# A change to a kernel

A Trainium2 kernel in raw Bass. Each change is traced through the code before it is run; then its result is given, and at the end why.

## The inputs

From the reference program:

~~~python
kernel_name = 'mk_adaln_ffn_d1_seqx_r2_bef02c'
_drawn_inputs = setup_inputs
def setup_inputs(seed: int=0):
    np.random.seed(seed)
    _w = jnp.asarray
    def _rec_inputs():
        import jax
        import jax.numpy as jnp
        _rk = jax.random.key(seed)
        x = -0.000125 + 0.9999 * jax.random.normal(jax.random.fold_in(_rk, 1), (8, 512, 2048), jnp.float32)
        _lenS = 512 - jax.random.randint(jax.random.fold_in(_rk, 7), (8,), 0, max(1, 512 // 4) + 1, jnp.int32)
        _lenS2 = 512 - jax.random.randint(jax.random.fold_in(_rk, 8), (8,), 0, max(1, 512 // 4) + 1, jnp.int32)
        itok_B_3_7 = jax.random.randint(jax.random.fold_in(_rk, 11), (8,), 3, 8, jnp.int32)
        return (x, itok_B_3_7)
    x, itok_B_3_7 = _rec_inputs()
    def _L0_cond_setup():
        import jax, jax.numpy as jnp
        import numpy as np
        RANK = 16
        ALPHA = 16.0
        SCALING = ALPHA / RANK
        N_ADAPTERS = 8
        IN_F = 2048
        OUT_F = 2048
        BATCH = 4
        SEQ = 1024
        key = jax.random.key(seed)
        kx, ka, kb, ki = jax.random.split(key, 4)
        x = jax.random.normal(kx, (BATCH, SEQ, IN_F), dtype=jnp.float32)
        A = jax.random.normal(ka, (N_ADAPTERS, OUT_F, RANK), dtype=jnp.float32) * 0.02
        B = jax.random.normal(kb, (N_ADAPTERS, RANK, IN_F), dtype=jnp.float32) * 0.02
        adapter_ids = jax.random.randint(ki, (BATCH,), 0, N_ADAPTERS, dtype=jnp.int32)
        return {'x': x, 'A': A, 'B': B, 'adapter_ids': adapter_ids}
    _L0_cond_all = _L0_cond_setup()
    _L0_cond_in = {k: v for k, v in _L0_cond_all.items() if k in ('A', 'B')}
    del _L0_cond_all
    def _L0_ffn_setup():
        import jax, jax.numpy as jnp
        import numpy as np
        TOP_K = 2
        SCALING = 32.0 / 64.0
        key = jax.random.key(seed)
        ks = jax.random.split(key, 6)
        Bsz, S, Din, Dout, R, E = (4, 1024, 2048, 2048, 64, 16)
        x = jax.random.normal(ks[0], (Bsz, S, Din), dtype=jnp.float32)
        base_w = jax.random.normal(ks[1], (Dout, Din), dtype=jnp.float32) * 0.02
        base_b = jax.random.normal(ks[2], (Dout,), dtype=jnp.float32) * 0.02
        A = jax.random.normal(ks[3], (R, Din), dtype=jnp.float32) * (1.0 / np.sqrt(Din))
        B = jax.random.normal(ks[4], (E, Dout, R), dtype=jnp.float32) * 0.02
        router_w = jax.random.normal(ks[5], (E, Din), dtype=jnp.float32) * 0.02
        return {'x': x, 'base_w': base_w, 'base_b': base_b, 'A': A, 'B': B, 'router_w': router_w}
    _L0_ffn_all = _L0_ffn_setup()
    _L0_ffn_in = {k: v for k, v in _L0_ffn_all.items() if k in ('base_w', 'base_b', 'A', 'B', 'router_w')}
    del _L0_ffn_all
    return {'x': x, 'itok_B_3_7': itok_B_3_7, 'L0_cond_A': _L0_cond_in['A'], 'L0_cond_B': _L0_cond_in['B'], 'L0_ffn_base_w': _L0_ffn_in['base_w'], 'L0_ffn_base_b': _L0_ffn_in['base_b'], 'L0_ffn_A': _L0_ffn_in['A'], 'L0_ffn_B': _L0_ffn_in['B'], 'L0_ffn_router_w': _L0_ffn_in['router_w']}
def setup_inputs(seed=0):
    import zlib
    import numpy as np
    out = dict(_drawn_inputs(seed))
    spreads = {}
    factors = {'L0_ffn_base_b': 2.768, 'L0_ffn_A': 8.0, 'L0_ffn_B': 8.0, 'L0_ffn_router_w': 8.0}
    for name, (base, spread) in spreads.items():
        noise = np.random.default_rng([zlib.crc32(name.encode()), seed]).standard_normal(out[name].shape)
        drawn = base * np.exp(spread * noise) if base else spread * noise
        out[name] = jnp.asarray(drawn.astype(out[name].dtype))
    for name, factor in factors.items():
        out[name] = (out[name] * factor).astype(out[name].dtype)
    return out
~~~

## The kernel

This version passes the check below. Parts that the changes do not touch are left out, as marked.

~~~python
from contextlib import ExitStack
import concourse.bass as bass
from concourse import mybir
F32 = mybir.dt.float32
F32R = mybir.dt.float32r
I32 = mybir.dt.int32
U32 = mybir.dt.uint32
ALU = mybir.AluOpType
ACT = mybir.ActivationFunctionType
AX = mybir.AxisListType
P = 128
BANK = 512
RING = 8
XRING = 8
def adaln_ffn(nc, x, itok, cond_A, cond_B, base_w, base_b, ffn_A, ffn_B, router_w, out):
    NB, T, D = x.shape
    NAD, _, RK = cond_A.shape
    E, O, R = ffn_B.shape
    NT = T // P
    NC = D // BANK
    KD = D // P
    KC = KD // NC
    OC = O // BANK
    EH = E // 2
    NP = E // 2
    MT = OC * NT
    assert T == BANK and NB * RK == P and NAD * RK == P and 2 * R == P and EH * RK == P and D == O
    W_GROUPS = O // (NT * P)
    PIECES = 2 * W_GROUPS
    NW = PIECES * KD
    TB_R, TB = 2 * RK, 3 * RK
    SQ = 32
    RS = (R + E + SQ - 1) // SQ
    NQ = P // SQ
    BK = 2 * RK
    ET = BANK // P
    EG = 4
    GROUPS = E // EG * OC
    PER_C = E // EG
    WB = 4
    WN = BANK // 2
# ... lines 42 to 50 left out
    with ExitStack() as ctx:
        def sb(name, shape, dt=F32):
            return ctx.enter_context(nc.sbuf_tensor(name, shape, dt))
        def sem(name):
            return ctx.enter_context(nc.semaphore(name))
        def f32(ap):
            return ap.bitcast(F32)
        g_dram = nc.dram_tensor("g_hilo", (2, P, O), F32, kind="Internal").ap()
# ... lines 59 to 62 left out
        with (nc.sbuf_tensor("early", [P, 2, RING, WN], F32) as early,
              nc.sbuf_tensor("early_u", [P, 2, 2, EG, ET * R], F32) as early_u):
# ... lines 65 to 71 left out
        xT = sb("xT", [P, XRING, T])
# ... lines 73 to 76 left out
        bxp = tmp[:, 0, :]
        bx = sb("bx", [P, T])
        ident = sb("ident", [P, P])
        spread = sb("spread", [P, 2, P], F32R)
# ... lines 81 to 87 left out
        ssum = sb("ssum", [P, NT])
        rs = sb("rs", [P, NT])
        top = sb("top", [P, NT, 8])
        xh = xT[:, :, :].rearrange("p a (h m) -> p (a h) m", h=2)
        sel = xT[:, 0, 0:NT * 2 * E].rearrange("p (t k e) -> p t k e", t=NT, k=2)
        comb = xT[:, 1, 0:NT * E].rearrange("p (t e) -> p t e", t=NT)
        wt2 = xT[:, 1, 128:128 + 2 * NT].rearrange("p (t k) -> p t k", t=NT)
        topf = xT[:, 1, 256:256 + 2 * NT].rearrange("p (t k) -> p t k", t=NT)
        topi = xT[:, 1, 384:384 + 8 * NT].bitcast(U32).rearrange("p (t k) -> p t k", t=NT)
        combk = xT[:, 2:4, :].rearrange("p a (t e k) -> p (a t) e k", e=E, k=RK)
        flat = bexpT[:, :, :, :].rearrange("p c a o -> p (c a o)")
        def carve(at, n):
            return flat[:, at:at + n]
        conda_q = carve(0, D).rearrange("p (n f) -> p n f", n=NAD)
# ... lines 102 to 111 left out
        BR = O // P
# ... lines 113 to 116 left out
        ps = ctx.enter_context(nc.psum_tensor("ps", [P, 8, BANK], F32))
        HB, ACC, MISC, BXB = 2, 4, 6, 7
# ... lines 119 to 135 left out
        s_xe, s_bxq = sem("x_transposed"), sem("bx_products")
        s_bxhi, s_bxlo = sem("bx_partial_hi"), sem("bx_partial_lo")
        s_bxp, s_lg, s_rep, s_bx = sem("bx_partial"), sem("logits"), sem("bx_spread"), sem("bx_copied")
        s_lm, s_exp, s_comb, s_ct = sem("logits_minus_max"), sem("exp"), sem("comb"), sem("comb_transposed")
# ... lines 140 to 145 left out
        DVE_PER_FRONT = 17
        def need(eng, s, v):
            if v > 0:
                eng.wait_ge(s, v)
        class Batch:
            def __init__(self, n):
                self.n, self.half, self.q = n, n // 2, n % 2
        def batches(step):
            for n in range(NB):
                step(Batch(n), Batch(n + 1) if n + 1 < NB else None)
        def is_last(f):
            return f.n + 1 >= NB
        X_AT = {82 + 3 * j // 2: j for j in range(KD)}
        BX_AFTER = {90: 4, 101: 8}
        SLOT_AT = {103: 8, 106: 9, 109: 10, 112: 11, 115: 12, 119: 13, 123: 14}
        SLOT_LAG = 4
        GA_AFTER, SEL_AFTER = 42, 62
        BT_AT, FA_AT, GA_AT, SEL_AT = 24, 36, 56, 72
        H_AFTER = 122
        E_AT = {30: 0, 50: 1, 62: 2, 74: 3, 82: 4, 88: 5, 92: 6, 99: 7, 107: 8, 116: 9}
        E_LATE = {0: 10, 1: 11, 2: 12, 3: 13, 5: 14, 6: 15}
        E_SLOT = (0, 1, 2, 4, 3, 0, 1, 2, 0, 1, 3, 4, 5, 6, 0, 1)
        E_LOAD_AT = {31: 3, 32: 4, 51: 5, 62: 6, 63: 7, 89: 8, 93: 9, 102: 10, 103: 11, 106: 12, 110: 13, 117: 14, 120: 15}
        PIECE_AT, X0_AT = {26: 5, 51: 6, 64: 7}, 32
        GLO_AT = 40
        XRES_AT, XQ_AT = {81: 0, 97: 1, 112: 2, 119: 3}, 108
        EB = 0
        WIDE_FROM = 2 * NT
        def e_bank(g):
            return EB if g >= len(E_AT) or g % 2 else HB
        def e_where(g):
            return g // PER_C, g % 2, g // 2 % 2
        def e_users(g):
            return [k for k in range(g) if E_SLOT[k] == E_SLOT[g]]
# ... lines 180 to 191 left out
        def load_small(eng, qs):
            for q in qs:
                eng.dma_start(ffna_q[q * SQ:(q + 1) * SQ, 0:R // SQ, :], ffna_v[q]).then_inc(s_small, 16)
                eng.dma_start(ffna_q[q * SQ:q * SQ + E, R // SQ, :], router_w[:, q * BANK:(q + 1) * BANK])\
                   .then_inc(s_small, 16)
        def load_cond_b(eng, qs):
            for q in qs:
                eng.dma_start(condb_q[q * SQ:(q + 1) * SQ], condb_v[q]).then_inc(s_condb, 16)
        T_FIRST = {m: (2 * m, 2 * m + 1) for m in range(8)}
        T_AHEAD = {12: (0,), 13: (1,), 14: (2,), 15: (3, 4)}
        T_AT = {0: (5, 6), 1: (7,), 4: (8, 9), 5: (10, 11), 6: (12, 13), 7: (14, 15)}
        REFILL_AT = {4: 0, 8: 1}
        def bx_before(m):
            return {4: range(0, KD), 8: range(KD, 2 * KD)}.get(m, ())
        def ring_place(f, j):
            return (j + KD // 2) % KD if f.n > 1 else j
        H_LO_AT = 1
        BXP_AT = 8
        SPREAD_AT, MAX_AT, EXP_AT, TOP_AT, COMB_AT, COMBK_AT = 9, 9, 9, 10, 11, 12
        REP_AT, CT_AT = 10, 13
        UP_AT = {13: 0, 14: 1}
        def load_xquad(eng, b, g, qs):
            for q in qs:
                eng.dma_start(xquad[q * SQ:(q + 1) * SQ, g], x_q[b, g, q]).then_inc(s_xquad[g], 16)
        def load_x0(eng, qs):
            for q in qs:
                eng.dma_start(xquad0[q * SQ:(q + 1) * SQ], x_0[q]).then_inc(s_x0[q // 2], 16)
        def load_w(eng, n, qs):
            need(eng, s_wt, (n - WB + 1) * KD)
            for q in qs:
                eng.dma_start(w_in[n % WB][q * SQ:(q + 1) * SQ], w_q[n, q]).then_inc(s_load[q // 2][n % WB], 16)
        def load_xres(eng, b, c):
            eng.dma_start(xres[:, :, c * BANK:(c + 1) * BANK],
                          x_v[b, :, :, c * BANK:(c + 1) * BANK]).then_inc(s_xres[c], 16)
        def load_first_xres(eng, k, h):
            eng.wait_ge(s_wt, (5 + k % 2) * KD)
            half = slice(h * (P // 2), (h + 1) * (P // 2))
            ts, cols = slice(k % 2 * 2, k % 2 * 2 + 2), slice(k // 2 * 2 * BANK, (k // 2 + 1) * 2 * BANK)
            eng.dma_start(xres[half, ts, cols], x_v[0, half, ts, cols]).then_inc(s_xres[k], 16)
        def xquad_free(eng, f, g):
            eng.wait_ge(s_xe, (2 * f.n + g + 1) * KD)
        def load_cond_a(eng, h):
            half = slice(h * (P // 2), (h + 1) * (P // 2))
            eng.dma_start(conda_q[half], condA_q[half]).then_inc(s_conda, 16)
        def tile_bank(n, m):
            return (ACC, ACC + 1)[m % 2] if n * MT + m < WIDE_FROM else (ACC, ACC + 1, EB, EB + 1)[m % 4]
        def adapter(eng, b):
            return eng.value_load(tok[0:1, b:b + 1], min_val=0, max_val=NAD - 1)
        block = ctx.enter_context(nc.Block())
        @block.sync
        def _(sp):
            def store_g(g):
                sp.wait_ge(s_glo, g + 1)
                sp.dma_start(g_dram[:, :, g * BANK:(g + 1) * BANK].rearrange("l p o -> p l o"),
                             g_out[g]).then_inc(s_gst[g], 16)
# ... lines 247 to 305 left out
            def step(b, f):
                for c in range(OC):
                    if f is None and c == OC - 1:
                        for t in range(NT):
                            sp.wait_ge(s_out, b.n * MT + NT * c + t + 1)
                            sp.dma_start(out_v[b.n, :, t, c * BANK:(c + 1) * BANK],
                                         xres[:, t, c * BANK:(c + 1) * BANK]).then_inc(s_store[c], 16)
                        continue
                    if f is not None and c < 2 and not is_last(f):
                        xquad_free(sp, f, c)
                        load_xquad(sp, f.n + 1, c, range(0, NQ // 2))
                    sp.wait_ge(s_out, b.n * MT + NT * (c + 1))
                    sp.dma_start(out_v[b.n, :, :, c * BANK:(c + 1) * BANK],
                                 xres[:, :, c * BANK:(c + 1) * BANK]).then_inc(s_store[c], 16)
                    if f is None:
                        continue
                    load_gm(f.n, c)
                    if c > 0:
                        reload(b, f, c - 1)
                if f is not None:
                    reload(b, f, OC - 1)
            def reload(b, f, c):
                sp.wait_ge(s_store[c], b.n * 16 + 16)
                load_xres(sp, f.n, c)
# ... lines 330 to 333 left out
        def _(pool):
            pool.memset(ffna_q[:, R // SQ, :], 0.0).then_inc(s_const, 1)
            pool.wait_ge(s_const, 1)
            pool.memset(ident[:, :], 0.0).then_inc(s_idn, 1)
            pool.wait_ge(s_idn, 1)
            pool.affine_select(out=ident[:, :], in_=ident[:, :], compare_op=ALU.not_equal, fill=1.0, base=0,
                               pattern=[[-1, P]], channel_multiplier=1).then_inc(s_idn, 1)
            fills = [(f32(gm_r[64:P, :]), 0.0), (table[:, :, :], 0.0), (f32(sbx_r[64:P, :, :]), 1.0)]
            pool.wait_ge(s_idn, 2)
            for n, (where, value) in enumerate(fills):
                pool.memset(where, value).then_inc(s_const, 1)
                pool.wait_ge(s_const, n + 2)
            pool.iota(iota_e[:, :], [[1, E]], base=0, channel_multiplier=0,
                      allow_small_or_imprecise_dtypes=True).then_inc(s_iota, 1)
            pool.wait_ge(s_iota, 1)
            pool.wait_ge(s_tok, 16)
            ids = [adapter(pool, b) for b in range(NB)]
            pool.wait_ge(s_bias, 16)
            pool.tensor_copy(bias_n[:, 1, :].bitcast(F32R), bias_n[:, 0, :]).then_inc(s_biashi, 1)
            pool.wait_ge(s_biashi, 1)
            pool.tensor_tensor(bias_n[:, 2, :].bitcast(F32R), bias_n[:, 0, :], bias_n[:, 1, :], ALU.subtract)\
                .then_inc(s_biaslo, 1)
            pool.wait_ge(s_bT, KC)
            pool.wait_ge(s_biaslo, 1)
            for b in range(NB):
                pool.tensor_copy(bT[:, :, b // 2, b % 2 * RK:(b % 2 + 1) * RK],
                                 bT_all[:, :, bass.ds(ids[b], 1), :].rearrange("p j n k -> p j (n k)"))\
                    .then_inc(s_bsel, 1)
            def front(f):
                pool.wait_ge(s_table, 4)
                need(pool, s_h, (f.n - 1) * 2 * OC)
                need(pool, s_lg, f.n - 1)
                pool.tensor_copy(cur[:, f.q, :], table[:, f.n, :]).then_inc(s_cur, 1)
                pool.wait_ge(s_cur, f.n + 1)
                pool.wait_ge(s_sbhi, f.n + 1)
                pool.tensor_tensor(sbx_r[32:64, f.q, :], bx[32:64, :], f32(sbx_r[32:64, f.q, :]), ALU.subtract)\
                    .then_inc(s_sblo, 1)
                pool.wait_ge(s_sblo, f.n + 1)
                if f.n == 0:
                    pool.wait_ge(s_ef, max(g for g in range(GROUPS) if E_SLOT[g] == 2) + 1)
                for h in range(2):
                    pool.wait_ge(s_uhi, f.n * 2 + h + 1)
                    pool.tensor_tensor(u_r[:, f.q, 1, h, :], tmp[:, h, :], f32(u_r[:, f.q, 0, h, :]),
                                       ALU.subtract).then_inc(s_ulo, 1)
            pool.wait_ge(s_biaslo, 1)
            front(Batch(0))
            def step(b, f):
                if f is not None:
                    front(f)
            batches(step)
        @block.scalar
        def _(act):
            def copy(dst, src):
                return act.activation(dst, src, ACT.Copy)
# ... lines 388 to 402 left out
            def copy_experts(g):
                act.wait_ge(s_ef, g + 1)
                for at, there, count in ((0, s_a, NB), (0, s_bT, KC), (1, s_fat, 2), (1, s_sm, 1),
                                         (2, s_xe, 2 * KD)):
                    if g == PER_C * at:
                        act.wait_ge(there, count)
                c, q, i = e_where(g)
                src = ps[:, e_bank(g):e_bank(g) + 2, :].rearrange("p b o -> p (b o)")\
                    .rearrange("p (a h m) -> p a m h", a=EG, h=2)
                dst = bexpT[q * R:(q + 1) * R, c, i * EG:(i + 1) * EG, :].rearrange("r a (m h l) -> r l a m h", h=2, l=2)
                for l in range(2):
                    ins = copy(dst[:, l], src[l * R:(l + 1) * R])
                ins.then_inc(s_ec, 1)
            def last_g_hi():
                g = W_GROUPS - 1
                act.wait_ge(s_wmm, NW)
                act.wait_ge(s_ulo, 2)
                copy(g_out[g][:, 0, :].bitcast(F32R), ps[:, ACC + g % 2, :]).then_inc(s_ghi, 1)
            def h_hi(b, c):
                for h in range(2):
                    act.wait_ge(s_h, (b.n * OC + c) * 2 + h + 1)
                    if h == 0:
                        need(act, s_acc, (b.n * OC + c - 1) * NT)
                    copy(h_r[:, c % 2, 0, h, :], ps[:, HB + h, :]).then_inc(s_hhi, 1)
            def slot(f, m, refill=True):
                if refill and m in REFILL_AT and not is_last(f):
                    xquad_free(act, f, REFILL_AT[m])
                    load_xquad(act, f.n + 1, REFILL_AT[m], range(NQ // 2, NQ))
                if m == BXP_AT:
                    act.wait_ge(s_bxq, (f.n + 1) * 2 * KD)
                    if f.n < 2:
                        act.wait_ge(s_gst[2 * f.n + 1], 16)
                    need(act, s_ulo, f.n * 2)
                    copy(bxp, ps[:, BXB, :]).then_inc(s_bxp, 1)
                    need(act, s_rep, f.n)
                    copy(bxs_r[:, 0, :], ps[:, BXB, :]).then_inc(s_bxhi, 1)
                if m == EXP_AT:
                    act.wait_ge(s_lm, f.n + 1)
                    act.activation(ex[:, :, :], ex[:, :, :], ACT.Exp).then_inc(s_exp, 1)
                if m == REP_AT:
                    act.wait_ge(s_rep, f.n + 1)
                    need(act, s_up, f.n * 2)
                    need(act, s_sblo, f.n)
                    copy(bx[:, :], ps[:, BXB, :]).then_inc(s_bx, 1)
                    act.wait_ge(s_bx, f.n + 1)
                    need(act, s_acc, (f.n - 1) * MT)
                    copy(sbx_r[0:64, f.q, :], bx[0:64, :]).then_inc(s_sbhi, 1)
                if m == COMBK_AT:
                    act.wait_ge(s_comb, f.n + 1)
                    for a in range(2):
                        copy(combk[:, 2 * a:2 * a + 2].rearrange("p t e k -> p (t e) k"),
                             comb[:, 2 * a:2 * a + 2].rearrange("p t e -> p (t e)").unsqueeze(2)
                             .to_broadcast([P, 2 * E, RK])).then_inc(s_combk, 1)
                if m in UP_AT:
                    h = UP_AT[m]
                    act.wait_ge(s_up, f.n * 2 + h + 1)
                    if f.n == 1:
                        act.wait_ge(s_ef, GROUPS)
                    copy(u_r[:, f.q, 0, h, :], tmp[:, h, :]).then_inc(s_uhi, 1)
            first = Batch(0)
            for n in range(NW):
# ... lines 464 to 474 left out
                if n in E_AT:
                    copy_experts(E_AT[n])
                if n in SLOT_AT:
                    if SLOT_AT[n] in UP_AT:
                        act.wait_ge(s_gst[2], 16)
                    slot(first, SLOT_AT[n], False)
            act.wait_ge(s_wmm, NW)
            h_hi(first, 0)
            last_g_hi()
            act.wait_ge(s_wt, NW)
            load_xquad(act, 1, 1, (2, 3))
            def step(b, f):
                for c in range(OC):
                    for t in range(NT):
                        if t == H_LO_AT:
                            if c < OC - 1:
                                h_hi(b, c + 1)
                            elif f is not None:
                                h_hi(f, 0)
                        if b.n == 0 and c * NT + t in E_LATE:
                            copy_experts(E_LATE[c * NT + t])
                        if f is not None:
                            slot(f, c * NT + t)
            batches(step)
        @block.vector
        def _(dve):
# ... lines 501 to 511 left out
            def take_a():
                dve.wait_ge(s_conda, 32)
                for b in range(NB):
                    dve.tensor_copy(a_t[:, :, b * RK:(b + 1) * RK],
                                    conda_q[:, bass.ds(ids[b], 1), :].rearrange("p n (r k) -> p (n r) k", k=RK))\
                       .then_inc(s_a, 1)
            def ffna_transposes():
                dve.wait_ge(s_small, 2 * NQ * 16)
                by_r = ffna_q.rearrange("p t (l r) -> p r t l", l=SQ)
                to_r = ffnaT.rearrange("p r (t l) -> p r t l", l=SQ)
                for h in range(2):
                    part = slice(h * KD // 2, (h + 1) * KD // 2)
                    dve.transpose(to_r[:, part], by_r[:, part]).then_inc(s_fat, 1)
# ... lines 525 to 534 left out
            def b_transposes():
                dve.wait_ge(s_condb, 16 * NQ)
                for i in range(KC):
                    dve.transpose(bT_all[:, 4 * i:4 * i + 4, :, :].rearrange("p j n k -> p j (n k)")
                                  .rearrange("p j (t l) -> p j t l", l=SQ),
                                  condb_q[:, :, i * P:(i + 1) * P].rearrange("p t (j l) -> p j t l", l=SQ))\
                       .then_inc(s_bT, 1)
# ... lines 542 to 557 left out
            def take_g(g):
                dve.wait_ge(s_wmm, (g + 1) * 2 * KD)
                if g >= 2:
                    dve.wait_ge(s_gst[g - 2], 16)
                dve.tensor_copy(g_out[g][:, 0, :].bitcast(F32R), ps[:, ACC + g % 2, :]).then_inc(s_ghi, 1)
                g_lo(g)
            def g_lo(g):
                dve.wait_ge(s_ghi, g + 1)
                dve.tensor_tensor(g_out[g][:, 1, :].bitcast(F32R), ps[:, ACC + g % 2, :], g_out[g][:, 0, :],
                                  ALU.subtract).then_inc(s_glo, 1)
            def h_lo(b, c):
                for h in range(2):
                    dve.wait_ge(s_hhi, (b.n * OC + c) * 2 + h + 1)
                    dve.tensor_tensor(h_r[:, c % 2, 1, h, :], ps[:, HB + h, :], f32(h_r[:, c % 2, 0, h, :]),
                                      ALU.subtract).then_inc(s_hlo, 1)
            def x_transpose(f, k):
                g, j = k // KD, k % KD
                place = ring_place(f, j)
                cols = slice(j * SQ, (j + 1) * SQ)
                if f.n == 0:
                    src = xquad0[:, g * KD // 2:(g + 1) * KD // 2, cols]
                    if k == 0:
                        for half in range(2):
                            dve.wait_ge(s_x0[half], NQ // 2 * 16)
                else:
                    src = xquad[:, g, :, cols]
                    if j == 0:
                        dve.wait_ge(s_xquad[g], f.n * NQ * 16)
                if g == 0 and place == 0:
                    need(dve, s_ct, f.n * 2)
                if f.n < 2 and g == 0 and j in (KD // 2, 3 * KD // 4):
                    dve.wait_ge(s_ef, [e for e in range(GROUPS) if E_SLOT[e] == j // 4 + 1][f.n] + 1)
                need(dve, s_bxq, f.n * 2 * KD + (0 if f.n == 2 and g == 0 else k - KD + 1))
                dve.transpose(xh[:, place, :].rearrange("p (t l) -> p t l", l=SQ), src).then_inc(s_xe, 1)
            def slot(f, m, x_too=True):
                base = f.n * DVE_PER_FRONT
                at = {MAX_AT: 0, TOP_AT: 1, COMB_AT: 10}.get(m, 0)
                count = [at]
                def link(ins):
                    count[0] += 1
                    return ins.then_inc(s_dve, 1)
                def after(n=None):
                    dve.wait_ge(s_dve, base + (count[0] if n is None else n))
                def wide(ap):
                    return ap.unsqueeze(2).to_broadcast([P, NT, E])
                for j in (T_FIRST if f.n == 1 else T_AT).get(m, ()) if x_too else ():
                    x_transpose(f, 2 * j)
                    x_transpose(f, 2 * j + 1)
                if m == MAX_AT:
                    dve.wait_ge(s_bxp, f.n + 1)
                    dve.wait_ge(s_bxhi, f.n + 1)
                    dve.tensor_tensor(bxs_r[:, 1, :], bxp, f32(bxs_r[:, 0, :]), ALU.subtract).then_inc(s_bxlo, 1)
                    dve.wait_ge(s_lg, f.n + 1)
                    lg = ps[:, MISC, 0:NT * E].rearrange("p (t e) -> p t e", t=NT)
                    link(dve.tensor_reduce(mx[:, :], lg, AX.X, ALU.max))
                    after()
                    dve.tensor_tensor(ex[:, :, :], lg, wide(mx[:, :]), ALU.subtract).then_inc(s_lm, 1)
                if m == TOP_AT:
                    dve.wait_ge(s_exp, f.n + 1)
                    link(dve.tensor_reduce(ssum[:, :], ex[:, :, :], AX.X, ALU.add))
                    after()
# ... lines 619 to 630 left out
                            link(ins)
                    link(dve.scalar_tensor_tensor(out=rs[:, :], in0=top[:, :, 0], scalar=1e-6, in1=top[:, :, 1],
                                                  op0=ALU.add, op1=ALU.add))
                if m == COMB_AT:
                    after()
                    link(dve.reciprocal(ssum[:, :], rs[:, :]))
                    link(dve.tensor_copy(topf[:, :, :], topi[:, :, 0:2]))
# ... lines 638 to 645 left out
                        link(dve.tensor_tensor(sel[:, :, k, :], sel[:, :, k, :], wide(wt2[:, :, k]), ALU.mult))
                    after()
                    dve.tensor_tensor(comb[:, :, :], sel[:, :, 0, :], sel[:, :, 1, :], ALU.add).then_inc(s_comb, 1)
                if m in UP_AT:
                    h = UP_AT[m]
                    dve.wait_ge(s_ct, f.n * 2 + h + 1)
                    dve.wait_ge(s_bx, f.n + 1)
                    need(dve, s_ulo, f.n * 2 - 2 + h + 1)
# ... lines 654 to 656 left out
            for n in range(NW):
# ... lines 658 to 674 left out
                if n >= GLO_AT and n % (2 * KD) == GLO_AT % (2 * KD):
                    take_g(n // (2 * KD) - 1)
                if n - SLOT_LAG in SLOT_AT:
                    slot(first, SLOT_AT[n - SLOT_LAG], False)
            h_lo(first, 0)
            g_lo(W_GROUPS - 1)
            def step(b, f):
                for c in range(OC):
                    for t in range(NT):
                        m = c * NT + t
                        if t == H_LO_AT:
                            if c < OC - 1:
                                h_lo(b, c + 1)
                            elif f is not None:
                                h_lo(f, 0)
                        if f is not None and m == MT - 1:
                            slot(f, m)
                        dve.wait_ge(s_acc, b.n * MT + m + 1)
                        if b.n == 0 and m % 2 == 0:
                            dve.wait_ge(s_xres[c // 2 * 2 + t // 2], 32)
                        elif t == 0:
                            dve.wait_ge(s_xres[c], b.n * 16 + 32)
                        xs = xres[:, t, c * BANK:(c + 1) * BANK]
                        dve.tensor_tensor(xs, ps[:, tile_bank(b.n, m), :], xs, ALU.add).then_inc(s_out, 1)
                        if f is not None and m < MT - 1:
                            slot(f, m)
                        if b.n + 2 < NB:
                            for j in T_AHEAD.get(m, ()):
                                x_transpose(Batch(b.n + 2), 2 * j)
                                x_transpose(Batch(b.n + 2), 2 * j + 1)
            batches(step)
        @block.tensor
        def _(pe):
            pe.wait_ge(s_idn, 2)
            def flip(bank, at, src, n=P):
                return pe.transpose(ps[:, bank, at:at + n], src, ident[0:n, 0:n])
            def w_product(n):
# ... lines 712 to 719 left out
            def expert_flips(g):
                pe.wait_ge(s_ein[E_SLOT[g]], 32 * (len(e_users(g)) + 1))
                need(pe, s_ec, g - 1 if g < len(E_AT) else g)
                for k in range(2 * EG):
                    ins = flip(e_bank(g) + k // 4, k % 4 * P, e_in[E_SLOT[g]][:, k // 2, k % 2 * P:(k % 2 + 1) * P])
                ins.then_inc(s_ef, 1)
            def ga_products():
                pe.wait_ge(s_fat, 2)
                for s in range(KD):
                    ins = pe.matmul(ps[0:R + E, MISC, 0:P], ffnaT[:, s, 0:R + E], a_t[:, s, :], start=(s == 0),
                                    stop=(s == KD - 1))
                ins.then_inc(s_sm, 1)
            def sel_products():
                pe.wait_ge(s_grs, 1)
                for b in range(NB):
                    ins = pe.matmul(ps[:, MISC, P + b * E:P + (b + 1) * E], grT[:, b].rearrange("e g k -> e (g k)"),
                                    ident[0:E, 0:E], start=True, stop=True)
                ins.then_inc(s_sel, 1)
            def h_products(b, c):
                pe.wait_ge(s_cur, b.n + 1)
                if b.n == 0:
                    pe.wait_ge(s_ec, max(PER_C * (c + 1), len(E_AT) - 1))
                for h in range(2):
                    need(pe, s_hlo, (b.n * OC + c - 1) * 2 + h + 1)
                    for j in range(4):
                        ins = pe.matmul(ps[32 * j:32 * j + 32, HB + h, :], cur[:, b.q, 0:2 * RK],
                                        bexpT[:, c, 4 * h + j, :], start=True, stop=True)
                    ins.then_inc(s_h, 1)
            def tile_products(b, c, t):
                m = c * NT + t
                acc = ps[:, tile_bank(b.n, m), :]
                if b.n == 0 and m == 0:
                    pe.wait_ge(s_biasrow, 32)
                if m == 0:
                    pe.wait_ge(s_ulo, b.n * 2 + 2)
                    pe.wait_ge(s_sblo, b.n + 1)
                if t == 0:
                    pe.wait_ge(s_gm[c], b.n * 64 + 64)
                    pe.wait_ge(s_hlo, (b.n * OC + c) * 2 + 2)
                if b.n == 0 and m == 1:
                    pe.wait_ge(s_glo, W_GROUPS)
                if b.n * MT + m < WIDE_FROM + 2:
                    need(pe, s_out, b.n * MT + m - 1)
                else:
                    pe.wait_ge(s_out, b.n * MT + m - 3)
                if b.n == 0 and m == WIDE_FROM + 2:
                    pe.wait_ge(s_ec, GROUPS)
                tok_t = slice(t * P, (t + 1) * P)
                for h in range(2):
                    hi, lo = h_r[:, c % 2, 0, h, :], h_r[:, c % 2, 1, h, :]
                    pe.matmul(acc, u_r[:, b.q, 0, h, tok_t], hi, start=(h == 0), stop=False)
                    pe.matmul(acc, u_r[:, b.q, 0, h, tok_t], lo, start=False, stop=False)
                    pe.matmul(acc, u_r[:, b.q, 1, h, tok_t], hi, start=False, stop=False)
                pe.matmul(acc, sbx_r[:, b.q, tok_t], gm_r[:, c * BANK:(c + 1) * BANK], start=False, stop=True)\
                  .then_inc(s_acc, 1)
            def bx_products(f, m):
                for k in bx_before(m):
                    g, j = k // KD, k % KD
                    if k == 0:
                        need(pe, s_up, f.n * 2)
                        pe.wait_ge(s_bsel, NB)
                    pe.wait_ge(s_xe, f.n * 2 * KD + k + 1)
                    at = j % NQ * SQ
                    pe.matmul(ps[at:at + BK, BXB, g * (T // 2):(g + 1) * (T // 2)], bT[:, j, f.half, :],
                              xh[:, ring_place(f, j), :], start=(j < NQ), stop=(j >= KD - NQ)).then_inc(s_bxq, 1)
            def slot(f, m):
                if m == SPREAD_AT:
                    pe.wait_ge(s_bxp, f.n + 1)
                    pe.wait_ge(s_cur, f.n + 1)
                    for t in range(NT):
                        ins = pe.matmul(ps[:, MISC, t * E:(t + 1) * E], bxp[:, t * P:(t + 1) * P],
                                        cur[:, f.q, TB_R:TB_R + E], start=True, stop=True)
                    ins.then_inc(s_lg, 1)
                if m == REP_AT:
                    pe.wait_ge(s_bxhi, f.n + 1)
                    pe.wait_ge(s_bxlo, f.n + 1)
                    pe.matmul(ps[:, BXB, :], spread[:, f.q, :], bxs_r[:, 0, :], start=True, stop=False)
                    pe.matmul(ps[:, BXB, :], spread[:, f.q, :], bxs_r[:, 1, :], start=False, stop=True)\
                      .then_inc(s_rep, 1)
                if m == CT_AT:
                    pe.wait_ge(s_combk, f.n * 2 + 2)
                    for h in range(2):
                        if h == 1:
                            pe.wait_ge(s_bx, f.n + 1)
                        for t in range(NT):
                            w = combk[:, t, h * EH:(h + 1) * EH, :].rearrange("p e k -> p (e k)")
                            ins = flip((MISC, BXB)[h], t * P, w)
                        ins.then_inc(s_ct, 1)
# ... lines 808 to 823 left out
            def step(b, f):
                for c in range(OC):
                    if c < OC - 1:
                        h_products(b, c + 1)
                    elif f is not None:
                        h_products(f, 0)
                    for t in range(NT):
                        if f is not None:
                            bx_products(f, c * NT + t)
                        tile_products(b, c, t)
                        if b.n == 0 and c * NT + t in E_LATE:
                            expert_flips(E_LATE[c * NT + t])
                        if f is not None:
                            slot(f, c * NT + t)
            batches(step)
_INS = ["x", "itok_B_3_7", "L0_cond_A", "L0_cond_B", "L0_ffn_base_w", "L0_ffn_base_b", "L0_ffn_A", "L0_ffn_B",
        "L0_ffn_router_w"]
def kernel(**inputs):
# ... lines 842 to 846 left out
    for name in _INS:
        a = np.ascontiguousarray(inputs[name])
        arrays[f"in_{name}"] = a
        args.append(nc.dram_tensor(f"in_{name}", a.shape, mybir.dt.from_np(a.dtype), kind="ExternalInput").ap())
    shape = inputs["x"].shape
    args.append(nc.dram_tensor("out_0", shape, F32, kind="ExternalOutput").ap())
# ... lines 853 to 856 left out
~~~

## The check

Each version is built for the chip and then run in the instruction-level simulator with its race detector on. The run must end, and the outputs must be finite and agree with the reference within bounds. A version can fail by a data race, a semaphore race, a deadlock, NaN or inf, wrong values, a read of memory that it has not written, or a refusal by the build. The simulator fills memory that was never written with NaN and refuses most reads of bytes that still belong to an earlier tile.

## Change 1, to the kernel above

~~~diff
--- before.py
+++ after.py
@@ -1,3 +1,4 @@
+from collections import namedtuple
 from contextlib import ExitStack
 import concourse.bass as bass
 from concourse import mybir
@@ -88,13 +89,14 @@
         ssum = sb("ssum", [P, NT])
         rs = sb("rs", [P, NT])
         top = sb("top", [P, NT, 8])
+        router = sb("router", [P, 4, T])
         xh = xT[:, :, :].rearrange("p a (h m) -> p (a h) m", h=2)
-        sel = xT[:, 0, 0:NT * 2 * E].rearrange("p (t k e) -> p t k e", t=NT, k=2)
-        comb = xT[:, 1, 0:NT * E].rearrange("p (t e) -> p t e", t=NT)
-        wt2 = xT[:, 1, 128:128 + 2 * NT].rearrange("p (t k) -> p t k", t=NT)
-        topf = xT[:, 1, 256:256 + 2 * NT].rearrange("p (t k) -> p t k", t=NT)
-        topi = xT[:, 1, 384:384 + 8 * NT].bitcast(U32).rearrange("p (t k) -> p t k", t=NT)
-        combk = xT[:, 2:4, :].rearrange("p a (t e k) -> p (a t) e k", e=E, k=RK)
+        sel = router[:, 0, 0:NT * 2 * E].rearrange("p (t k e) -> p t k e", t=NT, k=2)
+        comb = router[:, 1, 0:NT * E].rearrange("p (t e) -> p t e", t=NT)
+        wt2 = router[:, 1, 128:128 + 2 * NT].rearrange("p (t k) -> p t k", t=NT)
+        topf = router[:, 1, 256:256 + 2 * NT].rearrange("p (t k) -> p t k", t=NT)
+        topi = router[:, 1, 384:384 + 8 * NT].bitcast(U32).rearrange("p (t k) -> p t k", t=NT)
+        combk = router[:, 2:4, :].rearrange("p a (t e k) -> p (a t) e k", e=E, k=RK)
         flat = bexpT[:, :, :, :].rearrange("p c a o -> p (c a o)")
         def carve(at, n):
             return flat[:, at:at + n]
@@ -156,7 +158,7 @@
         def is_last(f):
             return f.n + 1 >= NB
         X_AT = {82 + 3 * j // 2: j for j in range(KD)}
-        BX_AFTER = {90: 4, 101: 8}
+        BX_AFTER = {90: (0, KD), 101: (KD, 2 * KD)}
         SLOT_AT = {103: 8, 106: 9, 109: 10, 112: 11, 115: 12, 119: 13, 123: 14}
         SLOT_LAG = 4
         GA_AFTER, SEL_AFTER = 42, 62
@@ -197,19 +199,39 @@
         def load_cond_b(eng, qs):
             for q in qs:
                 eng.dma_start(condb_q[q * SQ:(q + 1) * SQ], condb_v[q]).then_inc(s_condb, 16)
-        T_FIRST = {m: (2 * m, 2 * m + 1) for m in range(8)}
-        T_AHEAD = {12: (0,), 13: (1,), 14: (2,), 15: (3, 4)}
-        T_AT = {0: (5, 6), 1: (7,), 4: (8, 9), 5: (10, 11), 6: (12, 13), 7: (14, 15)}
-        REFILL_AT = {4: 0, 8: 1}
-        def bx_before(m):
-            return {4: range(0, KD), 8: range(KD, 2 * KD)}.get(m, ())
-        def ring_place(f, j):
-            return (j + KD // 2) % KD if f.n > 1 else j
+        AHEAD_AT, LATE_AT = 10, MT // 4
+        X_GROUPS = (11, 22)
+        FIRST_GROUPS = (8, 22)
+        def x_transposes(b, m):
+            if b == 0:
+                first = [(1, k) for k in range(4 * m, 4 * m + 4) if m < 8]
+                return first + [(2, k) for k in range(4 * (m - AHEAD_AT), 4 * (m - AHEAD_AT) + 4) if m >= AHEAD_AT]
+            if m < LATE_AT:
+                return [(b + 1, 2 * KD - 2 * LATE_AT + 2 * m + i) for i in range(2)]
+            return [(b + 2, 2 * (m - LATE_AT) + i) for i in range(2)]
+        def bx_groups(b, m):
+            if b == 0 and m in (4, 8):
+                return [(1, (0, KD) if m == 4 else (KD, 2 * KD))]
+            ahead, now = FIRST_GROUPS if b == 0 else X_GROUPS, FIRST_GROUPS if b == 1 else X_GROUPS
+            if m == 12:
+                return [(b + 2, (0, ahead[0]))]
+            if b > 0 and m == 0:
+                return [(b + 1, (now[0], now[1]))]
+            if b > 0 and m == 4:
+                return [(b + 1, (now[1], 2 * KD))]
+            return []
+        def refills(b, m):
+            if b == 0:
+                return {4: [(2, 0)], 8: [(2, 1)]}.get(m, [])
+            return {0: [(3, 0)] if b == 1 else [], 4: [(b + 2, 1)], 12: [(b + 3, 0)]}.get(m, [])
+        def present(wanted):
+            return [p for p in wanted if p[0] < NB]
         H_LO_AT = 1
-        BXP_AT = 8
-        SPREAD_AT, MAX_AT, EXP_AT, TOP_AT, COMB_AT, COMBK_AT = 9, 9, 9, 10, 11, 12
-        REP_AT, CT_AT = 10, 13
-        UP_AT = {13: 0, 14: 1}
+        Steps = namedtuple("Steps", "bxp bx_lo logits peak exp spread top comb comb_k flips u")
+        FIRST_STEPS = Steps(8, 9, 9, 9, 9, 10, 10, 11, 12, 13, {13: (0,), 14: (1,)})
+        LATER_STEPS = Steps(4, 5, 7, 7, 7, 7, 8, 9, 10, 11, {11: (0, 1)})
+        def steps_of(f):
+            return FIRST_STEPS if f.n < 2 else LATER_STEPS
         def load_xquad(eng, b, g, qs):
             for q in qs:
                 eng.dma_start(xquad[q * SQ:(q + 1) * SQ, g], x_q[b, g, q]).then_inc(s_xquad[g], 16)
@@ -228,8 +250,8 @@
             half = slice(h * (P // 2), (h + 1) * (P // 2))
             ts, cols = slice(k % 2 * 2, k % 2 * 2 + 2), slice(k // 2 * 2 * BANK, (k // 2 + 1) * 2 * BANK)
             eng.dma_start(xres[half, ts, cols], x_v[0, half, ts, cols]).then_inc(s_xres[k], 16)
-        def xquad_free(eng, f, g):
-            eng.wait_ge(s_xe, (2 * f.n + g + 1) * KD)
+        def xquad_free(eng, n, g):
+            eng.wait_ge(s_xe, (2 * n - 1 + g) * KD)
         def load_cond_a(eng, h):
             half = slice(h * (P // 2), (h + 1) * (P // 2))
             eng.dma_start(conda_q[half], condA_q[half]).then_inc(s_conda, 16)
@@ -311,9 +333,9 @@
                             sp.dma_start(out_v[b.n, :, t, c * BANK:(c + 1) * BANK],
                                          xres[:, t, c * BANK:(c + 1) * BANK]).then_inc(s_store[c], 16)
                         continue
-                    if f is not None and c < 2 and not is_last(f):
-                        xquad_free(sp, f, c)
-                        load_xquad(sp, f.n + 1, c, range(0, NQ // 2))
+                    for n, g in present(refills(b.n, c * NT)):
+                        xquad_free(sp, n, g)
+                        load_xquad(sp, n, g, range(0, NQ // 2))
                     sp.wait_ge(s_out, b.n * MT + NT * (c + 1))
                     sp.dma_start(out_v[b.n, :, :, c * BANK:(c + 1) * BANK],
                                  xres[:, :, c * BANK:(c + 1) * BANK]).then_inc(s_store[c], 16)
@@ -424,11 +446,9 @@
                     if h == 0:
                         need(act, s_acc, (b.n * OC + c - 1) * NT)
                     copy(h_r[:, c % 2, 0, h, :], ps[:, HB + h, :]).then_inc(s_hhi, 1)
-            def slot(f, m, refill=True):
-                if refill and m in REFILL_AT and not is_last(f):
-                    xquad_free(act, f, REFILL_AT[m])
-                    load_xquad(act, f.n + 1, REFILL_AT[m], range(NQ // 2, NQ))
-                if m == BXP_AT:
+            def slot(f, m):
+                at = steps_of(f)
+                if m == at.bxp:
                     act.wait_ge(s_bxq, (f.n + 1) * 2 * KD)
                     if f.n < 2:
                         act.wait_ge(s_gst[2 * f.n + 1], 16)
@@ -436,10 +456,10 @@
                     copy(bxp, ps[:, BXB, :]).then_inc(s_bxp, 1)
                     need(act, s_rep, f.n)
                     copy(bxs_r[:, 0, :], ps[:, BXB, :]).then_inc(s_bxhi, 1)
-                if m == EXP_AT:
+                if m == at.exp:
                     act.wait_ge(s_lm, f.n + 1)
                     act.activation(ex[:, :, :], ex[:, :, :], ACT.Exp).then_inc(s_exp, 1)
-                if m == REP_AT:
+                if m == at.spread:
                     act.wait_ge(s_rep, f.n + 1)
                     need(act, s_up, f.n * 2)
                     need(act, s_sblo, f.n)
@@ -447,14 +467,13 @@
                     act.wait_ge(s_bx, f.n + 1)
                     need(act, s_acc, (f.n - 1) * MT)
                     copy(sbx_r[0:64, f.q, :], bx[0:64, :]).then_inc(s_sbhi, 1)
-                if m == COMBK_AT:
+                if m == at.comb_k:
                     act.wait_ge(s_comb, f.n + 1)
                     for a in range(2):
                         copy(combk[:, 2 * a:2 * a + 2].rearrange("p t e k -> p (t e) k"),
                              comb[:, 2 * a:2 * a + 2].rearrange("p t e -> p (t e)").unsqueeze(2)
                              .to_broadcast([P, 2 * E, RK])).then_inc(s_combk, 1)
-                if m in UP_AT:
-                    h = UP_AT[m]
+                for h in at.u.get(m, ()):
                     act.wait_ge(s_up, f.n * 2 + h + 1)
                     if f.n == 1:
                         act.wait_ge(s_ef, GROUPS)
@@ -475,9 +494,9 @@
                 if n in E_AT:
                     copy_experts(E_AT[n])
                 if n in SLOT_AT:
-                    if SLOT_AT[n] in UP_AT:
+                    if SLOT_AT[n] in FIRST_STEPS.u:
                         act.wait_ge(s_gst[2], 16)
-                    slot(first, SLOT_AT[n], False)
+                    slot(first, SLOT_AT[n])
             act.wait_ge(s_wmm, NW)
             h_hi(first, 0)
             last_g_hi()
@@ -493,6 +512,9 @@
                                 h_hi(f, 0)
                         if b.n == 0 and c * NT + t in E_LATE:
                             copy_experts(E_LATE[c * NT + t])
+                        for n, g in present(refills(b.n, c * NT + t)):
+                            xquad_free(act, n, g)
+                            load_xquad(act, n, g, range(NQ // 2, NQ))
                         if f is not None:
                             slot(f, c * NT + t)
             batches(step)
@@ -572,7 +594,6 @@
                                       ALU.subtract).then_inc(s_hlo, 1)
             def x_transpose(f, k):
                 g, j = k // KD, k % KD
-                place = ring_place(f, j)
                 cols = slice(j * SQ, (j + 1) * SQ)
                 if f.n == 0:
                     src = xquad0[:, g * KD // 2:(g + 1) * KD // 2, cols]
@@ -583,16 +604,14 @@
                     src = xquad[:, g, :, cols]
                     if j == 0:
                         dve.wait_ge(s_xquad[g], f.n * NQ * 16)
-                if g == 0 and place == 0:
-                    need(dve, s_ct, f.n * 2)
                 if f.n < 2 and g == 0 and j in (KD // 2, 3 * KD // 4):
                     dve.wait_ge(s_ef, [e for e in range(GROUPS) if E_SLOT[e] == j // 4 + 1][f.n] + 1)
-                need(dve, s_bxq, f.n * 2 * KD + (0 if f.n == 2 and g == 0 else k - KD + 1))
-                dve.transpose(xh[:, place, :].rearrange("p (t l) -> p t l", l=SQ), src).then_inc(s_xe, 1)
-            def slot(f, m, x_too=True):
+                need(dve, s_bxq, f.n * 2 * KD + k - KD + 1)
+                dve.transpose(xh[:, j, :].rearrange("p (t l) -> p t l", l=SQ), src).then_inc(s_xe, 1)
+            def slot(f, m):
                 base = f.n * DVE_PER_FRONT
-                at = {MAX_AT: 0, TOP_AT: 1, COMB_AT: 10}.get(m, 0)
-                count = [at]
+                at = steps_of(f)
+                count = [{at.top: 1, at.comb: 10}.get(m, 0)]
                 def link(ins):
                     count[0] += 1
                     return ins.then_inc(s_dve, 1)
@@ -600,19 +619,17 @@
                     dve.wait_ge(s_dve, base + (count[0] if n is None else n))
                 def wide(ap):
                     return ap.unsqueeze(2).to_broadcast([P, NT, E])
-                for j in (T_FIRST if f.n == 1 else T_AT).get(m, ()) if x_too else ():
-                    x_transpose(f, 2 * j)
-                    x_transpose(f, 2 * j + 1)
-                if m == MAX_AT:
+                if m == at.bx_lo:
                     dve.wait_ge(s_bxp, f.n + 1)
                     dve.wait_ge(s_bxhi, f.n + 1)
                     dve.tensor_tensor(bxs_r[:, 1, :], bxp, f32(bxs_r[:, 0, :]), ALU.subtract).then_inc(s_bxlo, 1)
+                if m == at.peak:
                     dve.wait_ge(s_lg, f.n + 1)
                     lg = ps[:, MISC, 0:NT * E].rearrange("p (t e) -> p t e", t=NT)
                     link(dve.tensor_reduce(mx[:, :], lg, AX.X, ALU.max))
                     after()
                     dve.tensor_tensor(ex[:, :, :], lg, wide(mx[:, :]), ALU.subtract).then_inc(s_lm, 1)
-                if m == TOP_AT:
+                if m == at.top:
                     dve.wait_ge(s_exp, f.n + 1)
                     link(dve.tensor_reduce(ssum[:, :], ex[:, :, :], AX.X, ALU.add))
                     after()
@@ -631,7 +648,7 @@
                             link(ins)
                     link(dve.scalar_tensor_tensor(out=rs[:, :], in0=top[:, :, 0], scalar=1e-6, in1=top[:, :, 1],
                                                   op0=ALU.add, op1=ALU.add))
-                if m == COMB_AT:
+                if m == at.comb:
                     after()
                     link(dve.reciprocal(ssum[:, :], rs[:, :]))
                     link(dve.tensor_copy(topf[:, :, :], topi[:, :, 0:2]))
@@ -646,8 +663,7 @@
                         link(dve.tensor_tensor(sel[:, :, k, :], sel[:, :, k, :], wide(wt2[:, :, k]), ALU.mult))
                     after()
                     dve.tensor_tensor(comb[:, :, :], sel[:, :, 0, :], sel[:, :, 1, :], ALU.add).then_inc(s_comb, 1)
-                if m in UP_AT:
-                    h = UP_AT[m]
+                for h in at.u.get(m, ()):
                     dve.wait_ge(s_ct, f.n * 2 + h + 1)
                     dve.wait_ge(s_bx, f.n + 1)
                     need(dve, s_ulo, f.n * 2 - 2 + h + 1)
@@ -675,7 +691,7 @@
                 if n >= GLO_AT and n % (2 * KD) == GLO_AT % (2 * KD):
                     take_g(n // (2 * KD) - 1)
                 if n - SLOT_LAG in SLOT_AT:
-                    slot(first, SLOT_AT[n - SLOT_LAG], False)
+                    slot(first, SLOT_AT[n - SLOT_LAG])
             h_lo(first, 0)
             g_lo(W_GROUPS - 1)
             def step(b, f):
@@ -687,8 +703,6 @@
                                 h_lo(b, c + 1)
                             elif f is not None:
                                 h_lo(f, 0)
-                        if f is not None and m == MT - 1:
-                            slot(f, m)
                         dve.wait_ge(s_acc, b.n * MT + m + 1)
                         if b.n == 0 and m % 2 == 0:
                             dve.wait_ge(s_xres[c // 2 * 2 + t // 2], 32)
@@ -696,12 +710,10 @@
                             dve.wait_ge(s_xres[c], b.n * 16 + 32)
                         xs = xres[:, t, c * BANK:(c + 1) * BANK]
                         dve.tensor_tensor(xs, ps[:, tile_bank(b.n, m), :], xs, ALU.add).then_inc(s_out, 1)
-                        if f is not None and m < MT - 1:
+                        if f is not None:
                             slot(f, m)
-                        if b.n + 2 < NB:
-                            for j in T_AHEAD.get(m, ()):
-                                x_transpose(Batch(b.n + 2), 2 * j)
-                                x_transpose(Batch(b.n + 2), 2 * j + 1)
+                        for n, k in present(x_transposes(b.n, m)):
+                            x_transpose(Batch(n), k)
             batches(step)
         @block.tensor
         def _(pe):
@@ -772,8 +784,8 @@
                     pe.matmul(acc, u_r[:, b.q, 1, h, tok_t], hi, start=False, stop=False)
                 pe.matmul(acc, sbx_r[:, b.q, tok_t], gm_r[:, c * BANK:(c + 1) * BANK], start=False, stop=True)\
                   .then_inc(s_acc, 1)
-            def bx_products(f, m):
-                for k in bx_before(m):
+            def bx_products(f, span):
+                for k in range(*span):
                     g, j = k // KD, k % KD
                     if k == 0:
                         need(pe, s_up, f.n * 2)
@@ -781,22 +793,23 @@
                     pe.wait_ge(s_xe, f.n * 2 * KD + k + 1)
                     at = j % NQ * SQ
                     pe.matmul(ps[at:at + BK, BXB, g * (T // 2):(g + 1) * (T // 2)], bT[:, j, f.half, :],
-                              xh[:, ring_place(f, j), :], start=(j < NQ), stop=(j >= KD - NQ)).then_inc(s_bxq, 1)
+                              xh[:, j, :], start=(j < NQ), stop=(j >= KD - NQ)).then_inc(s_bxq, 1)
             def slot(f, m):
-                if m == SPREAD_AT:
+                at = steps_of(f)
+                if m == at.logits:
                     pe.wait_ge(s_bxp, f.n + 1)
                     pe.wait_ge(s_cur, f.n + 1)
                     for t in range(NT):
                         ins = pe.matmul(ps[:, MISC, t * E:(t + 1) * E], bxp[:, t * P:(t + 1) * P],
                                         cur[:, f.q, TB_R:TB_R + E], start=True, stop=True)
                     ins.then_inc(s_lg, 1)
-                if m == REP_AT:
+                if m == at.spread:
                     pe.wait_ge(s_bxhi, f.n + 1)
                     pe.wait_ge(s_bxlo, f.n + 1)
                     pe.matmul(ps[:, BXB, :], spread[:, f.q, :], bxs_r[:, 0, :], start=True, stop=False)
                     pe.matmul(ps[:, BXB, :], spread[:, f.q, :], bxs_r[:, 1, :], start=False, stop=True)\
                       .then_inc(s_rep, 1)
-                if m == CT_AT:
+                if m == at.flips:
                     pe.wait_ge(s_combk, f.n * 2 + 2)
                     for h in range(2):
                         if h == 1:
@@ -828,8 +841,8 @@
                     elif f is not None:
                         h_products(f, 0)
                     for t in range(NT):
-                        if f is not None:
-                            bx_products(f, c * NT + t)
+                        for n, span in present(bx_groups(b.n, c * NT + t)):
+                            bx_products(Batch(n), span)
                         tile_products(b, c, t)
                         if b.n == 0 and c * NT + t in E_LATE:
                             expert_flips(E_LATE[c * NT + t])
~~~

### Trace

1. The diff, hunk by hunk:
   - A `namedtuple` import is added.
   - `router` [P, 4, T] F32 is added. `sel`, `comb`, `wt2`, `topf`, `topi` and `combk` move from `xT` into it.
   - `BX_AFTER` values become spans.
   - The `T_*` tables, `REFILL_AT`, `bx_before` and `ring_place` give way to `x_transposes`, `bx_groups`, `refills` and `present`. The step constants become `FIRST_STEPS` and `LATER_STEPS`.
   - `xquad_free` now takes the batch being loaded.
   - The sync and scalar queues take refills from `refills`, touching `xquad`, `s_xe` and `s_xquad`.
   - The scalar, vector and tensor `slot` functions read `steps_of(f)`.
   - `x_transpose` loses the ring rotation and its `s_ct` wait. Its calls move into the vector step loop after the slot.
   - The vector slot at m=15 moves after the tile add.
   - `bx_products` takes a span, and the tensor step loop calls it by `bx_groups(b.n, m)`. It touches bank BXB, `s_up`, `s_xe` and `s_bxq`.

2. Sizes: T=512, D=2048, NB=8, so NT=4, OC=4, KD=16, MT=16 and LATE_AT=4. `router` costs 4*512*4 = 8192 bytes per partition. Many allocations are in lines left out, so the total cannot be formed.

3. Router views. `sel` spans 4*2*16=128 columns of row 0. In row 1, `comb` is 0:64, `wt2` 128:136, `topf` 256:264 and `topi` 384:416. `combk` is rows 2 and 3, 1024 elements = 4*16*16. Shapes match the old ones. Is anything read before it is written? The printed writers and readers go through the same names. Part of the vector `slot` is left out, but it uses those names too. `combk` of front 1 is written after `s_comb` >= 2. The vector engine reaches that comb after front 0's u steps, which waited for `s_ct` 2, so front 0's flips have finished reading. The removed `need(dve, s_ct, ...)` protected xT bytes that the router no longer shares.

4. Transposes. For b=0, m=0..7 give (1, 4m..4m+3), which is k 0..31. For m=10..15 they give (2, 0..23). For b=1, m=0..3 give (2, 24..31) and m=4..15 give (3, 0..23). For b=6, n=8 is dropped by `present`. Each front gets all 32 in order, so `s_xe` counts keep their meaning. Is the ring slot free? k of batch 2 waits for `s_bxq` >= 64+k-15. For k=0 that is 49, which is front 1's product 16, reading xh place 0 for the second time. The place is free exactly then.

5. Refills. `refills(0,4)` is (2,0). `xquad_free` waits for `s_xe` >= (4-1)*16 = 48, which is front 1's group 0, transposed by m=3. `refills(0,8)` is (2,1) with `s_xe` >= 64, reached at m=7. For b=1, m=0 gives (3,0) with `s_xe` >= 80, and batch 2's k=15 comes at b=0, m=13. The old counts (2*f.n+g+1)*KD with f.n=n-1 are the same numbers.

6. Front 1's bx products. `bx_groups(0,4)` is (1,(0,16)), and k=0 needs `s_up` >= 2, which front 0 supplied before the step loop. It also needs `s_xe` up to 48, which the vector engine reaches after tile 3. At m=8, span (16,32) needs `s_xe` 64, reached after tile 7. Both are met, because tiles 3 and 7 precede them on the tensor queue.

7. Coverage of later spans. Batch 2 gets (0,8) at b=0 m=12, (8,22) at b=1 m=0 and (22,32) at b=1 m=4. Batch 3 gets (0,11), (11,22) and (22,32). Each is complete. One question is left: at the early first span, is bank BXB free, and can the wait that protects it be met?

8. For b>=1 the front f=b+1 is at least 2 and uses `LATER_STEPS`, whose flips are at 11 and u is `{11: (0, 1)}`. The span at m=12 has k=0 and waits for `s_up` >= 2*(b+2). Those increments come from slot(f,11) on the vector engine, fed by the tensor engine's slot(f,11). That is before m=12 in the tensor stream, so the wait can be met.

9. For b=0 the front is f=Batch(1). `return FIRST_STEPS if f.n < 2 else LATER_STEPS` gives it `FIRST_STEPS`. Mapping its eleven values onto the field names gives bxp 8, bx_lo 9, logits 9, peak 9, exp 9, spread 10, top 10, comb 11, comb_k 12, flips 13, u {13: (0,), 14: (1,)}. `bx_groups(0, 12)` skips the (4, 8) branch and returns `[(b + 2, (0, ahead[0]))]` = [(2,(0,8))], and `present` keeps it.

10. The tensor loop at b=0, m=12 runs `bx_products(Batch(n), span)` before `tile_products(b, c, t)`. Inside, k=0 hits `need(pe, s_up, f.n * 2)` with f.n=2, so it waits for `s_up` >= 4. What is the value? The scalar side waits for `s_up` at f.n*2+h+1, so each front adds one per h. Front 0 adds 2 in the weight loop through SLOT_AT entries 13 and 14. The increment itself lies in lines left out, but it sits in the `for h in at.u.get(m, ())` block behind its waits. Front 1 must supply 3 and 4.

11. Front 1's u step for h=0 is the vector engine's slot(f, 13), behind `dve.wait_ge(s_ct, f.n * 2 + h + 1)` = 3. `s_ct` 3 comes only from the tensor engine's `if m == at.flips`, at m=13. The vector engine also waits there for `s_acc` >= 14, and tile 13 comes after the stalled span. Even tile 12 is behind it. So the tensor engine waits for `s_up` 4, the vector engine stops at tile 12 on `s_acc` >= 13, and neither can move.

12. Could another queue break the cycle? The scalar and sync queues increment neither `s_up` nor `s_ct`. Pool increments `s_ulo` and `s_sblo` only. The old code placed the first span of batch 2 at m=4 of b=1, after front 1's u at m=14, so this wait was met there.

13. Anything met sooner? The vector step's transposes of batch 2 at m=10 and 11 read `xquad` group 0 after `s_xquad[0]` >= 128, with ring slots guarded as in step 4. `FIRST_STEPS` keeps front 0's and front 1's order as before. The `x_too` removal is consistent, since calls left `slot`. Nothing printed shows a race before m=12.

14. Weighing: the cyclic wait at b=0, m=12 does not depend on timing and occurs on every schedule. An SBUF overflow from the 8 KiB is possible but cannot be shown. The forecast is a hang, with the tensor engine held on `s_up` >= 4 while front 1's flips sit behind it at m=13.

Verdict before the run: it deadlocks (chance of passing: 3 in 100).

### Result

The version deadlocked.

~~~text
DeadlockException: Deadlock detected!
simulate(): machine quiescent with 7 timeline(s) still parked — deadlock:
  Core 0: DVE waits for PE, PE waits for DVE.
  Core 0: DVE is stuck at I-1884 (EventSemaphore, just before kernel.py:712): tile_done (Sem183) is 12 and must be >= 13. PE I-3719 (Matmult, kernel.py:785) would add 1, but comes 16 instructions after I-3694, where PE is stuck; 115 more instructions would add to it.
  Core 0: PE is stuck at I-3694 (EventSemaphore, just before kernel.py:795): u_product (Sem175) is 2 and must be >= 4. DVE I-1903 (TensorTensor, kernel.py:670) would add 1, but comes 10 instructions after I-1884, where DVE is stuck; 13 more instructions would add to it.
  Core 0: SP is stuck at I-188 (DMACopy, kernel.py:340): tile_added (Sem184) is 12 and must be >= 16. DVE I-1885 (TensorTensor, kernel.py:712) would add 1, but comes 1 instruction after I-1884, where DVE is stuck; 115 more instructions would add to it.
  Core 0: PL is stuck at I-609 (TensorTensor, kernel.py:398): u_hi (Sem176) is 2 and must be >= 3. ACT I-887 (Activation, kernel.py:409) would add 1, but comes 1 instruction after I-886, where ACT is stuck; 13 more instructions would add to it.
  Core 0: ACT is stuck at I-886 (EventSemaphore, just before kernel.py:409): u_product (Sem175) is 2 and must be >= 3. DVE I-1903 (TensorTensor, kernel.py:670) would add 1, but comes 10 instructions after I-1884, where DVE is stuck; 13 more instructions would add to it.
~~~

## Trying a fix

Step 11 found this cycle: PE holds `u_product` at 2 against 4, while DVE needs `tile_done` 13, which PE adds after its stalled span. The first span of batch 2 must follow front 1's steps at 13 and 14, so its b=0 place becomes m=15.

~~~diff
--- before.py
+++ after.py
@@ -214,5 +214,5 @@
                 return [(1, (0, KD) if m == 4 else (KD, 2 * KD))]
             ahead, now = FIRST_GROUPS if b == 0 else X_GROUPS, FIRST_GROUPS if b == 1 else X_GROUPS
-            if m == 12:
+            if m == (MT - 1 if b == 0 else 12):
                 return [(b + 2, (0, ahead[0]))]
             if b > 0 and m == 0:
~~~

At m=15 the tensor queue has issued tile 14 and both flips, so the vector slot at m=14 can raise `s_up` to 4 before its transposes. Transposes 16 to 23 need `s_bxq` 65 to 72, exactly what the eight products supply, and `s_acc` 16 follows them. Later batches keep m=12, after their u steps at 11. The main risk is a hidden race in the compressed later steps, whose left-out lines cannot be recounted. Chance of passing: 86 in 100.

The patched version passed the check.

The pass confirms that the wait on `s_up` >= 4 can be met at m=15 and that no race showed behind it; the patched version was not run on a chip. The patch cures the fault, since the wait stays and only the span moves. It gives up issuing batch 2's first eight products before tiles 12 to 14. By the printed waits, b=1, m=0 would also do, with span (0, 22).

## Why change 1 failed

The rule comes from the code and the message: no wait may need an increment that lies behind it in a cycle of in-order streams. In the original passing kernel batch 2's first span came at m=4 of `b.n == 1`, after front 1's u steps at 13 and 14 of `b.n == 0`.

A chip would hang too: the Trainium skill's page on debugging hangs names unsatisfiable semaphore waits as a cause.

The trace in hindsight. The forecast was right, and steps 9 to 11 decided it. Step 12 is false in "Pool increments `s_ulo` and `s_sblo` only": the printed Pool code also increments `s_const`, `s_idn`, `s_iota`, `s_biashi`, `s_biaslo`, `s_bsel` and `s_cur`; none is `s_up`, `s_ct` or `s_acc`, so the cycle stands. Step 10 rested on left-out lines for the `s_up` increment, which the message confirms as a DVE TensorTensor. Step 14 left the 8 KiB of `router` open; the failing version already built and ran as far as the deadlock, so it fits.

To carry over. When a pipelined stage is issued earlier for the next batch, find the position in the loop where the preceding batch gives each increment it waits for, separately for the first iterations if they use their own schedule table. Then follow what each of those increments waits for, and check that none of it lies behind the stage's new place in the queue that waits.
